# A change to a kernel

A Trainium2 kernel in raw Bass. Each change is traced through the code before it is run; then its result is given, and at the end why.

## The inputs

The reference program's inputs, by name, type and shape:

~~~text
L0_attn_x: float32 [4, 1024, 512]
L0_attn_norm1_w: float32 [512]
L0_attn_wq: float32 [512, 256]
L0_attn_wk: float32 [512, 256]
L0_attn_wv: float32 [512, 512]
L0_attn_w_ig: float32 [512, 8]
L0_attn_b_ig: float32 [8]
L0_attn_w_fg: float32 [512, 8]
L0_attn_b_fg: float32 [8]
L0_attn_w_og: float32 [512, 512]
L0_attn_mh_w: float32 [512]
L0_attn_w_out: float32 [512, 512]
L0_attn_norm2_w: float32 [512]
L0_attn_w_gate: float32 [512, 2048]
L0_attn_w_up: float32 [512, 2048]
L0_attn_w_down: float32 [2048, 512]
L0_ffn_lut: float32 [16]
L0_ffn_gate_idx: int32 [1376, 512]
L0_ffn_up_idx: int32 [1376, 512]
L0_ffn_down_idx: int32 [512, 1376]
~~~

## The kernel

This version passes the check below. Parts that the changes do not touch are left out, as marked.

~~~python
import concourse.bass as bass
from concourse import mybir
from contextlib import ExitStack
import numpy as np
P = 128
D = 512
KT = D // P
H = 8
DQ = 32
DV = 64
VS = DV + 1
G = 2
HG = H // G
BATCH, SEQ = 4, 1024
TOK = 512
NB = TOK // P
HALVES = SEQ // TOK
# ... lines 18 to 24 left out
UNITS = NB * G
# ... lines 26 to 78 left out
class Steps:
    def __init__(self, sem, per_pass, names, credit=0, ahead=0):
        self.sem, self.per_pass, self.names, self.credit, self.ahead = sem, per_pass, names, credit, ahead
    def of(self, at, k, name):
        n = len(self.names)
        step = self.names.index(name) + 1
        b, half = at
        const = (half * self.per_pass) * n + step + self.credit + self.ahead * n
        if isinstance(k, int):
            const, k = const + k * n, None
        value = b * (HALVES * self.per_pass * n) + const
        return value if k is None else value + k * n
    def before(self, at):
        return self.of(at, 0, self.names[0]) - 1
class FirstAhead(Steps):
    def __init__(self, sem, per_pass, names, early, credit=0):
        Steps.__init__(self, sem, per_pass, names, credit)
# ... lines 96 to 103 left out
class Tiles:
    def __init__(self, sems, per_pass, done):
        self.gate = Steps(sems["pe_gate"], per_pass, ["done"], credit=done)
        self.up = Steps(sems["pe_up"], per_pass, ["done"], credit=2 + done)
        self.down = Steps(sems["pe_down"], per_pass, ["done"], credit=2 + done)
        self.tanh = Steps(sems["act_tanh"], per_pass, ["done"], credit=done)
        self.hid = Steps(sems["act_hid"], per_pass, ["hi"], credit=done)
        self.gated = Steps(sems["vec_gate"], per_pass, ["done"], credit=1 + done)
        self.hm = Steps(sems["vec_hm"], per_pass, ["done"], credit=1 + done)
        self.low = Steps(sems["pool_hid"], per_pass, ["lo"], credit=1 + done)
def program(nc, x, w_attn, w_gates, norm1, b_gates, mh_w, norm2, w_mlp, lut, idx, out):
# ... lines 115 to 117 left out
    with ctx:
        def sb(name, shape, dt=f32):
            return ctx.enter_context(nc.sbuf_tensor(name, shape, dt))
        def sem(name):
            return ctx.enter_context(nc.semaphore(name))
        mlp_parts = nc.dram_tensor("mlp_parts", (NM, P, 6 * D), f32, kind="Internal").ap()
# ... lines 124 to 129 stand in the diff
        with nc.sbuf_tensor("look_w", [P, 16, D], f32) as look_w:
            pass
        with nc.sbuf_tensor("raw_mlp", [P, 4, 4 * D], f32) as raw_mlp:
            pass
        WVO = [sb(f"vo_w_{s}", [P, 2, KT, D], f32r) for s in ("hi", "lo")]
        WO = [sb(f"out_w_{s}", [P, KT, D], f32r) for s in ("hi", "lo")]
        WG = sb("gates_w", [P, KT, 2, 2 * H], f32r)
        with nc.sbuf_tensor("va_second", [P, NB * H * VS], f32) as va_second:
# ... lines 138 to 140 left out
        with nc.sbuf_tensor("first_rows", [P, 12, D], f32) as first_rows:
            pass
        W3 = sb("gud", [P, 2, 3, 2, D], f32r)
        XN = [sb(f"xn_{i}", [P, NB, D]) for i in range(2)]
        XH = [[sb(f"act{i}_{s}", [P, KT, TOK], f32r) for s in ("hi", "lo")] for i in range(2)]
        th = sb("th", [P, TOK])
        hm = sb("hm", [P, TOK])
# ... lines 148 to 154 stand in the diff
        ar = sb("ar", [P, HG, P])
        ex = sb("ex", [P, HG, P])
        ct = sb("ct", [P, HG, P])
        vw = sb("vw", [P, 2, HG, VS])
        tt = sb("tt", [P, HG, VS])
        hr = sb("hr", [P, H, VS])
        hn = sb("hn", [P, H, DV])
        kv = sb("kv", [P, G, HG, VS])
        kvc = sb("kvc", [P, G, VS])
        MX = sb("MX", [P, H, P], f32r)
        AL = sb("AL", [P, TOK], f32r)
        mhl = sb("mhl", [P, TOK])
# ... lines 167 to 202 left out
        def ah(at):
            flat = (hr if here(at, SECOND) else hn)[0:H, :, :].rearrange("p a b -> p (a b)")
            return flat[:, 0:TOK].bitcast(f32r)
        def qn(at, i):
            if here(at, SECOND):
                return th[:, i % 2 * H * DQ:(i % 2 + 1) * H * DQ]
            return vw[:, :, :, :].rearrange("p a b c -> p (a b c)")[:, i % 2 * H * DQ:(i % 2 + 1) * H * DQ]
        def va_(at):
# ... lines 211 to 218 stand in the diff
        ix = raw_gu[:, 0, :].rearrange("p (a n) -> p a n", a=2).bitcast(i32)
        yz = raw_gu[:, 1, :].rearrange("p (a n) -> p a n", a=2)
        xn_first = first_rows[:, 0:NB, :]
        ar2, ex2, ct2, qbd2 = [first_rows[:, NB + i, :].rearrange("p (h n) -> p h n", h=HG) for i in range(4)]
# ... lines 223 to 229 left out
        ACC = [ctx.enter_context(nc.psum_tensor(f"acc{i}", [P, D], f32)) for i in range(NB)]
        GB = ctx.enter_context(nc.psum_tensor("gate_bank", [P, TOK], f32))
        UB = ctx.enter_context(nc.psum_tensor("up_bank", [P, TOK], f32))
        A = ctx.enter_context(nc.psum_tensor("bank_a", [P, TOK], f32))
        B = ctx.enter_context(nc.psum_tensor("bank_b", [P, TOK], f32))
        AB = [B, A]
# ... lines 236 to 252 left out
        ld_wg = sem("ld_wg")
        ld_wr = [sem(f"ld_wr{i}") for i in range(2)]
# ... lines 255 to 260 stand in the diff
        look_b0 = sem("look_b0")
        look_act = sem("look_act")
# ... lines 263 to 282 left out
        pe_unit = FirstAhead(sem("pe_unit"), UNITS, ["exponents", "scores", "values", "state"], 2, credit=1)
        pe_hoT = Steps(sem("pe_hoT"), NB, ["done"])
        pe_out = Steps(sem("pe_out"), NB, ["done"])
        pe_h2T = Steps(sem("pe_h2T"), NB, ["done"])
# ... lines 287 to 293 stand in the diff
        act_hoT = Steps(sem("act_hoT"), NB, ["hi"])
        act_h2T = Steps(sem("act_h2T"), NB, ["hi"])
        act_xT = Steps(sem("act_xT"), NB, ["hi"], ahead=NB)
        ROWS = ["natural", "summed", "scaled", "biased", "m0", "g0", "cum", "a", "a_hi", "a_lo", "max", "m_hi", "m_lo",
# ... lines 298 to 303 stand in the diff
        vec_x1 = Steps(sem("vec_x1"), NB, ["x1", "stats", "mv", "ms", "ms2"])
        vec_h2 = Steps(sem("vec_h2"), NB, ["done"])
        vec_h2S = Steps(sem("vec_h2S"), NB, ["scaled"])
        vec_h2T = Steps(sem("vec_h2T"), NB, ["lo"], credit=1)
# ... lines 308 to 310 left out
        vec_xT = Steps(sem("vec_xT"), NB, ["lo"], ahead=NB)
        vec_out = Steps(sem("vec_out"), NB, ["done"], credit=1)
        pool_mx = Steps(sem("pool_mx"), NB, ["done"], credit=1)
        act_qbd = Steps(sem("act_qbd"), UNITS, ["h0", "h1", "h2", "h3"])
        pool_vw = Steps(sem("pool_vw"), UNITS, ["done"])
# ... lines 316 to 318 left out
        vec_rest = Steps(sem("vec_rest"), 2 * NB, ["done"], credit=1 - BATCH * HALVES * 2 * NB)
# ... lines 320 to 329 left out
        MLP = Tiles(tile_sems, NM, 0)
        GHO = Tiles(tile_sems, NF, BATCH * HALVES * (NM - NF))
        POOL_CONSTS = 14
        IDENT_DONE = 3
        FIRST, SECOND, TAIL = (0, 0), (0, 1), (BATCH, 0)
        def here(at, place):
            return isinstance(at[0], int) and at == place
        def previous(at):
            return at[0], at[1] - 1
# ... lines 339 to 376 left out
        def pick(at, u, even, odd):
            return odd if here(at, FIRST) and u % 2 else even
        def xt_bank(at, i):
            return ACC[2 + i % 2] if here(at, FIRST) else (B, A, GB, UB)[i]
        def ho_bank(at, i):
# ... lines 382 to 387 stand in the diff
            return WQ[s] if kind == 0 else WVO[s][:, kind - 1, :, :] if kind < 3 else WO[s]
        def loads(of, at, t):
# ... lines 390 to 392 left out
            done = BATCH * HALVES * (NM - NF) // 2
# ... lines 394 to 397 left out
        def tiles_left(e, steps, at):
            if not here(at, FIRST):
                e.wait_ge(steps.sem, steps.before(previous(at)))
        def wait(e, steps, at, k, name="done"):
            e.wait_ge(steps.sem, steps.of(at, k, name))
        block = ctx.enter_context(nc.Block())
        @block.sync
        def _(sp):
# ... lines 406 to 413 left out
            for dst, src in ((n1[:], norm1), (lt[:], lut), (n2[:], norm2), (gb[:], b_gates)):
                sp.dma_start(dst, src).then_inc(ld_const, 16)
            sp.dma_start(raw_dn[:, 0:KT * 2 * H], w_gates).then_inc(ld_wg, 16)
            def load_w(kind):
                for z in range(2):
                    dst = XN[1][:, 2 * z:2 * z + 2, :].rearrange("p k n -> p (k n)") if kind == 1 else raw_gu[:, z, :]
                    sp.dma_start(dst, w_attn[2 * kind + z]).then_inc((ld_wv if kind == 1 else ld_wr)[z], 16)
# ... lines 421 to 428 left out
            def load_mlp(m):
                dst = raw_part(m).rearrange("p g n -> p (g n)")
                sp.dma_start(dst, w_mlp[m]).then_inc(ld_mlp[m % 4], 16)
# ... lines 432 to 441 left out
            def load_gu(of, at, t):
                z = slot(of, at, t)
                sp.wait_ge(of.up.sem, of.up.of(at, t, "done") - 2)
                src = (mlp_parts if of is MLP else ghost_parts)[t, :, 0:4 * D]
                sp.dma_start(W3[:, z, 0:2, :, :].rearrange("p g z n -> p (g z n)").bitcast(f32), src).then_inc(ld_gu[z], 16)
            def load_dn(of, at, t):
                z = slot(of, at, t)
                sp.wait_ge(of.down.sem, of.down.of(at, t, "done") - 2)
                src = (mlp_parts if of is MLP else ghost_parts)[t, :, 4 * D:6 * D]
                sp.dma_start(W3[:, z, 2, :, :].rearrange("p z n -> p (z n)").bitcast(f32), src).then_inc(ld_dn[z], 16)
# ... lines 452 to 462 left out
            def store_xt(n, parts):
                for s in range(2):
                    src = parts[s][:, :, :].rearrange("p k n -> p (k n)").bitcast(f32)
                    if isinstance(n, int):
                        dst = xt_parts[n, s]
                    else:
                        dst = xt_parts[bass.ds(n, 1), s].rearrange("a p n -> (a p) n")
                    sp.dma_start(dst, src).then_inc(st_xt, 16)
# ... lines 471 to 476 stand in the diff
            sp.dma_start(xn_first, rows_of(x, TOK)).then_inc(ld_x[1], 16)
# ... lines 478 to 482 left out
            load_w(3)
# ... lines 484 to 489 stand in the diff
            wait(sp, pe_v, SECOND, NB - 1)
# ... lines 491 to 497 left out
            def tiles(at):
                b, half = at
                mb = previous(at)
# ... lines 501 to 506 stand in the diff
                            store_dn(t - 1)
                        if 1 <= t and t + 3 < NM:
                            load_mlp(t + 3)
                    elif t + 1 < NM:
                        load_gu(MLP, mb, t + 1)
                    elif here(at, TAIL):
# ... lines 513 to 518 left out
                    if t == 0 and not here(at, SECOND):
                        wait(sp, vec_out, previous(mb), NB - 1)
                        sp.sem_inc(sp_passed, 1)
                        first = (b * HALVES + half) * TOK + -2 * TOK
                        sp.dma_start(rows_of(mlp_rows, first), XN[1 - half][:]).then_inc(st_mlp[1 - half], 16)
                        if not here(at, TAIL):
                            pair_stored(sp, at, span_of(kind)[0] - 1)
                            sp.sem_inc(sp_passed, 1)
                            reload_vo(2)
# ... lines 528 to 533 stand in the diff
                            reload_vo(1)
                        upto = uppers_by(kind, t) if t == NM - 1 else uppers_by(kind, t - 1) if t else 0
# ... lines 536 to 538 left out
                    if here(at, TAIL):
# ... lines 540 to 544 left out
                    if t == 11:
                        wait(sp, vec_x1, at, NB - 1, "x1")
                        sp.sem_inc(sp_passed, 1)
                        sp.dma_start(rows_of(x1_rows, (b * HALVES + half) * TOK), XN[half][:]).then_inc(st_x1, 16)
# ... lines 549 to 566 left out
            sp.wait_ge(ld_vo[0], 32 + 32 * HALVES * (BATCH - 1))
            sp.wait_ge(ld_vo[1], 32 * HALVES * (BATCH - 1))
            sp.wait_ge(st_xt, 32 * (BATCH * HALVES - 1))
            sp.wait_ge(st_x1, 16 * BATCH * HALVES)
            blocks = [(BATCH + n // HALVES, n % HALVES) for n in range(BATCH * HALVES)]
            for n, at in enumerate(blocks):
                half = at[1]
                for t in range(NF):
# ... lines 575 to 587 left out
                    if t == 3:
                        if n:
                            wait(sp, vec_out, blocks[n - 1], NB - 1)
                            sp.dma_start(rows_of(out, (n - 1) * TOK), rest[1 - half]).then_inc(st_out[1 - half], 16)
# ... lines 592 to 597 left out
                    if t == 5:
                        sp.wait_ge(vec_rest.sem, vec_rest.before(at))
                        sp.dma_start(rest[2], rows_of(x1_rows, n * TOK)).then_inc(ld_rest[1], 16)
                    if t == 6:
# ... lines 602 to 604 left out
                        sp.dma_start(rest[3], rows_of(mlp_rows, n * TOK)).then_inc(ld_rest[2], 16)
# ... lines 606 to 613 left out
        def _(pe):
            pe.sem_inc(pe_unit.sem, 1)
            pe.sem_inc(MLP.up.sem, 2)
            pe.sem_inc(MLP.down.sem, 2)
            def split(dst, lhs, rhs, first=True, last=True):
                for k, (l, r) in enumerate(zip(lhs, rhs)):
                    for n, (a, c) in enumerate(((0, 0), (0, 1), (1, 0))):
                        mm = pe.matmul(dst, l[a], r[c], start=first and k == 0 and n == 0,
# ... lines 622 to 626 left out
            def toks(i):
                return slice(i * P, (i + 1) * P)
            def proj(at, n, begin=0, end=3 * KT):
# ... lines 630 to 639 left out
                elif n < 2:
                    wait(pe, vec_xT, previous(at), NB - 2 + n, "lo")
# ... lines 642 to 647 left out
                for c in range(begin, end):
                    k, (a, w) = c // 3, ((0, 0), (0, 1), (1, 0))[c % 3]
                    mm = pe.matmul(pj_bank(at, n)[:], XH[at[1]][a][:, k, toks(i)], w_part(w, kind)[:, k, :],
                                   start=c == 0, stop=c == 3 * KT - 1)
                if end == 3 * KT:
                    mm.then_inc((pe_qk, pe_v, pe_o)[kind].sem, 1)
            def transposes(dst, srcs, stage):
                for k, s in enumerate(srcs):
                    mm = pe.transpose(dst[:, k * P:(k + 1) * P], s, ident[:])
                mm.then_inc(stage.sem, 1)
# ... lines 658 to 664 stand in the diff
                           + [kn_(at)[:, i, g * P:(g + 1) * P] for g in range(G)], pe_qkT)
            def unit_1(at, u):
                j, g = u // G, u % G
# ... lines 668 to 672 left out
                elif here(at, FIRST):
                    if u >= 2:
                        wait(pe, vec_unit, at, u - 2, "heads")
                elif u >= 4 and u % 2 == 1 or u == 3:
                    wait(pe, vec_hoT, at, u // 2 - 1, "lo")
                else:
# ... lines 679 to 699 stand in the diff
                mm.then_inc(pe_unit.sem, 1)
            def unit_3(at, u):
                j, g = u // G, u % G
                wait(pe, vec_unit, at, u, "before")
                wait(pe, pool_vw, at, u)
                for h in range(HG):
                    mm = pe.matmul(pick(at, u, B, ACC[1])[h * DQ:(h + 1) * DQ, 0:VS], kn_(at)[:, j, g * P + h * DQ:g * P + (h + 1) * DQ],
                                   vw[:, u % 2, h, :], start=True, stop=True, tile_position=(0, h * DQ))
                mm.then_inc(pe_unit.sem, 1)
            def ho_T(at, i):
                wait(pe, vec_norm, at, i, "gated")
                if not here(at, FIRST):
                    wait(pe, vec_unit, at, min(2 * i + 2, UNITS - 1), "heads")
                elif i == 0:
                    wait(pe, vec_rows, SECOND, 0, "summed")
# ... lines 715 to 721 stand in the diff
                wait(pe, vec_hoT, at, NB - 1, "lo")
                if here(at, FIRST):
                    if i == 0:
                        wait(pe, vec_unit, at, UNITS - 1, "update")
                        wait(pe, act_v, SECOND, NB - 1)
                        pe.wait_ge(pool_w, 2)
                elif i == 0:
                    wait(pe, vec_unit, at, UNITS - 1, "update")
                elif i >= 2:
                    wait(pe, vec_x1, at, i - 2, "x1")
                split((ACC[i] if here(at, FIRST) else AB[i % 2])[:], [pair(XH[at[1]], S_, k, toks(i)) for k in range(KT)],
# ... lines 733 to 743 left out
            def x_T(at, i, src):
# ... lines 745 to 747 left out
                elif here(at, FIRST):
                    if i >= 2:
                        wait(pe, vec_xT, at, i - 2, "lo")
                elif i < 2:
                    wait(pe, vec_h2S, at, i + 2, "scaled")
                else:
                    wait(pe, MLP.gated if i == 2 else MLP.hm, previous(at), NM - 1)
                transposes(xt_bank(at, i), [src[:, i, k * P:(k + 1) * P] for k in range(KT)], pe_xT)
            def gate(of, at, t, act, stage=None):
                z = slot(of, at, t)
                if of is MLP and here(at, FIRST):
                    pe.wait_ge(mlp_lo[0], t + 1)
# ... lines 760 to 766 stand in the diff
                    if of is MLP:
                        wait(pe, vec_h2T, at, NB - 1, "lo")
                        if not stage:
                            wait(pe, vec_xT, at, NB - 1, "lo")
                    elif here(at, TAIL):
                        wait(pe, vec_xT, previous(at), NB - 1, "lo")
                    else:
                        n = (at[0] - BATCH) * HALVES + at[1]
                        pe.wait_ge(ld_xt[n % 2], 32 * ((n + 1) // 2))
                    pe.sem_inc(pe_passed, 1)
                split(GB[:], [(W3[:, z, 0, 0, toks(k)], W3[:, z, 0, 1, toks(k)]) for k in range(KT)],
# ... lines 778 to 786 left out
            def down(of, at, t, last):
# ... lines 788 to 800 left out
                wait(pe, of.low, at, t, "lo")
                for i in range(NB):
                    mm = pe.matmul(ACC[i][:], HH[1][:, toks(i)], W3[:, z, 2, 0, :], start=False, stop=t == last)
                mm.then_inc(of.down.sem, 1)
            def gates(at):
                if here(at, FIRST):
                    pe.wait_ge(vec_w, KT)
                wait(pe, vec_xT, previous(at), NB - 1, "lo")
# ... lines 809 to 811 left out
                for k in range(KT):
                    pe.matmul(UB[0:4 * H, :], WG[:, k, :, :], XH[at[1]][0][:, k, :], start=k == 0, stop=False)
                    mm = pe.matmul(UB[0:2 * H, :], WG[:, k, 0, :], XH[at[1]][1][:, k, :], start=False, stop=k == KT - 1)
                mm.then_inc(pe_gates.sem, 1)
            def natural(at):
                wait(pe, act_gates, at, 0, "logits")
                pe.sem_inc(pe_passed, 1)
                for i in range(NB):
                    mm = pe.transpose(UB[:, i * 4 * H:(i + 1) * 4 * H], gts(at)[:, toks(i)], ident[0:4 * H, 0:4 * H])
                mm.then_inc(pe_gates.sem, 1)
            def gate_rows(at):
                wait(pe, act_gates, at, 0, "log")
                if here(at, SECOND):
                    wait(pe, vec_hoT, FIRST, NB - 2, "lo")
                pe.sem_inc(pe_passed, 1)
                for i in range(NB):
                    mm = pe.transpose(UB[0:40, toks(i)], gt[:, i, :], ident[:])
                mm.then_inc(pe_gates.sem, 1)
            def factors(at):
# ... lines 831 to 835 left out
                for g in range(G):
                    c = NB * RW + g * NB
                    mm = pe.matmul(UB[:, c:c + NB], rep[:, g * HG:(g + 1) * HG, :], rwe[0:H, P - 1::P],
# ... lines 839 to 907 left out
            for u in range(UNITS):
                if u + 1 < UNITS:
                    unit_1(FIRST, u + 1)
                if u == 0:
                    gates(SECOND)
                elif u < 7:
# ... lines 914 to 922 stand in the diff
                if u in (3, 5, 7):
                    ho_T(FIRST, u // 2 - 1)
# ... lines 925 to 956 left out
        def _(act):
            def x_T(at, i):
                wait(act, pe_xT, at, i)
                if not here(at, PRE) and not here(at, FIRST):
                    wait(act, MLP.up, previous(at), NM - 1)
                act.activation(XH[1 - at[1] % 2][0][:, :, i * P:(i + 1) * P], xt_bank(at, i)[:].rearrange("p (k n) -> p k n", k=KT),
                               ACT.Copy).then_inc(act_xT.sem, 1)
            def tanh(of, at, t, stage=None):
# ... lines 965 to 967 left out
                act.wait_ge(of.hm.sem, of.hm.of(at, t, "done") - 1)
                act.activation(th[:], GB[:], ACT.Tanh, scale=0.5).then_inc(of.tanh.sem, 1)
            def hid(of, at, t):
                wait(act, of.hm, at, t)
                act.wait_ge(of.down.sem, of.down.of(at, t, "done") - 1)
                act.activation(HH[0][:], hm[:], ACT.Copy).then_inc(of.hid.sem, 1)
# ... lines 974 to 1046 left out
            def upper(at, n):
# ... lines 1048 to 1050 left out
                act.activation(pair[:, 0, :].bitcast(f32r), level_of(n, 2), ACT.Copy).then_inc(ghost_hi, 1)
# ... lines 1052 to 1059 left out
            def logits(at):
# ... lines 1061 to 1063 left out
                act.activation(gts(at)[:, :], UB[0:4 * H, :], ACT.Copy).then_inc(act_gates.sem, 1)
# ... lines 1065 to 1072 left out
            def gate_rows(at):
# ... lines 1074 to 1076 left out
                elif here(at, SECOND):
                    act.wait_ge(pe_unit.sem, pe_unit.before(at))
                else:
                    act.wait_ge(st_mlp[1 - at[1]], at[0] * 16)
                act.activation(rows(at)[1], UB[32:40, :], ACT.Copy).then_inc(act_gates.sem, 1)
            def a_high(at):
                wait(act, vec_rows, at, 0, "a_hi")
                act.activation(AL[64:64 + H, :], ah(at).bitcast(f32), ACT.Copy).then_inc(act_gates.sem, 1)
# ... lines 1085 to 1088 left out
            def qk(at, i):
# ... lines 1090 to 1094 left out
                elif not here(at, SECOND):
                    act.wait_ge(pe_unit.sem, pe_unit.before(at))
                act.activation(qn(at, i), bank[:, 0:H * DQ], ACT.Copy, scale=R1[:, 1, i:i + 1]).then_inc(act_qk.sem, 1)
# ... lines 1098 to 1107 stand in the diff
                    act.wait_ge(pool_ones, 1)
                act.activation(va_(at)[:, i * H * VS:(i + 1) * H * VS].rearrange("p (h d) -> p h d", h=H)[:, :, 0:DV],
                               pj_bank(at, NB + i)[:].rearrange("p (h d) -> p h d", h=H), ACT.Copy,
# ... lines 1111 to 1118 left out
            def front(at):
# ... lines 1120 to 1147 left out
                    o(at, i)
                if here(at, FIRST):
# ... lines 1150 to 1165 stand in the diff
                if u == 0:
                    wait(act, pe_gates, at, 0, "factors")
                act.activation(pick(at, u, ex, ex2)[:, :, :], pick(at, u, ar, ar2)[:, :, :], ACT.Exp).then_inc(act_unit.sem, 1)
            def ho_T(at, i):
                wait(act, pe_hoT, at, i)
                act.activation(XH[at[1]][0][:, :, i * P:(i + 1) * P], ho_bank(at, i)[:].rearrange("p (k n) -> p k n", k=KT),
                               ACT.Copy).then_inc(act_hoT.sem, 1)
            def units_first():
                at = SECOND
                qbd_(FIRST, 0)
# ... lines 1176 to 1181 stand in the diff
                        ho_T(FIRST, u // 2 - 2)
                    if u == 1:
                        logits(at)
                    if u == 2:
                        qk(at, 0)
# ... lines 1187 to 1194 stand in the diff
                        v(at, u - 6)
                ho_T(FIRST, 2)
# ... lines 1197 to 1203 left out
                for part in (0, 1):
                    mlp_hi_(0, part)
                exps(at)
                for i in range(NB):
# ... lines 1208 to 1210 left out
                    act.activation(XH[0][0][:, :, i * P:(i + 1) * P], ct[:, :, :] if i % 2 else qbd[:, :, :],
                                   ACT.Copy).then_inc(act_h2T.sem, 1)
# ... lines 1213 to 1215 left out
                for part in (0, 1):
                    mlp_hi_(1, part)
            def tiles(at):
                mb = previous(at)
                stage = None if here(at, TAIL) else at
                def h2_T(i):
                    wait(act, vec_h2S, at, i, "scaled")
# ... lines 1223 to 1230 stand in the diff
                        if here(at, SECOND) and t >= 2:
                            mlp_hi_(t, 1)
                    tanh(MLP, mb, t, stage)
                    if stage and t < UNITS:
# ... lines 1235 to 1242 left out
                    if looks(at) and not stage:
                        if t == 0:
                            act.wait_ge(ld_vo[0], 32 + 32 * HALVES * (BATCH - 1))
                            act.wait_ge(ld_vo[1], 32 * HALVES * (BATCH - 1))
# ... lines 1247 to 1254 stand in the diff
                        ho_T(at, NB - 1)
                    if looks(at):
# ... lines 1257 to 1264 left out
            with act.Fori(1, BATCH) as b:
                for half in range(HALVES):
# ... lines 1267 to 1278 left out
        def _(dve):
# ... lines 1280 to 1308 left out
            def gates_lo():
                for k in range(KT):
                    dve.wait_ge(act_w, k + 1)
                    dve.scalar_tensor_tensor(WG[:, k, 1, :], raw_dn[:, k * 2 * H:(k + 1) * 2 * H], n1[:, k:k + 1],
                                             WG[:, k, 0, :].bitcast(f32), ALU.mult, ALU.subtract).then_inc(vec_w, 1)
# ... lines 1314 to 1377 left out
                dve.wait_ge(of.low.sem, of.low.of(at, t, "lo") - 1)
# ... lines 1379 to 1400 left out
            def h2_scale(at, i):
# ... lines 1402 to 1405 left out
                dst = ct if i % 2 else qbd
                src = ACC[i] if here(at, FIRST) else AB[i % 2]
                dve.tensor_tensor(dst[:, :, :], src[:].rearrange("p (k n) -> p k n", k=KT),
                                  n2[:].unsqueeze(2).to_broadcast([P, KT, P]), ALU.mult).then_inc(vec_h2S.sem, 1)
            def h2_lo(at, i):
                dst = ct if i % 2 else qbd
# ... lines 1412 to 1420 left out
            def gate_sums(at):
                row.n[at[1]] = 0
                wait(dve, pe_gates, at, 0, "natural")
                both = UB[:, 0:NB * 4 * H].rearrange("p (i s n) -> p i s n", i=NB, s=2)
# ... lines 1425 to 1461 left out
            def gate_factors(at):
# ... lines 1463 to 1468 left out
                row(at, "keys", dve.tensor_tensor(rw[32:32 + H, :].rearrange(blocks, j=NB),
                                                  a_.rearrange(blocks, j=NB), end, ALU.subtract))
                row(at, "bound", dve.tensor_tensor(rw[64:64 + H, :], g_, mx[:, 1:], ALU.subtract))
                row(at, "carry", dve.tensor_copy(gcar[:], g_[:, TOK - 1:TOK]))
            def row_factors(at):
                wait(dve, pe_gates, at, 0, "factors")
                row(at, "factors", dve.tensor_copy(rn[:], UB[:, 0:NB * RW + G * NB]))
            def open_gate(at, i):
                wait(dve, act_o, at, i)
                if i == 0:
                    wait(dve, act_gates, at, 0, "exps")
                    wait(dve, vec_rows, at, 0, "factors")
                    if here(at, SECOND):
# ... lines 1482 to 1487 stand in the diff
                    ln_square(FIRST)
# ... lines 1489 to 1497 stand in the diff
                    x_T(FIRST, 1)
# ... lines 1499 to 1510 left out
            def unit_1(at, u):
                wait(dve, pe_unit, at, u, "exponents")
# ... lines 1513 to 1528 left out
            def weights(at, u):
                wait(dve, act_unit, at, u, "exp")
                wait(dve, pe_unit, at, u, "scores")
                dve.tensor_tensor(pick(at, u, ct, ct2)[:, :, :],
                                  pick(at, u, B, ACC[1])[:].rearrange("p (h n) -> p h n", h=HG),
                                  pick(at, u, ex, ex2)[:, :, :], ALU.mult).then_inc(vec_unit.sem, 1)
            def unit_2(at, u):
                j, g = u // G, u % G
                wait(dve, pe_unit, at, u, "values")
                if u:
                    wait(dve, vec_unit, at, u - 1, "state")
                dve.tensor_tensor(tt[:, :, :], pick(at, u, B, ACC[1])[:, 0:HG * VS].rearrange("p (h n) -> p h n", h=HG),
                                  factor(j, 0, g * HG, HG, VS), ALU.mult).then_inc(vec_unit.sem, 1)
                wait(dve, vec_unit, at, u, "before")
                dve.tensor_tensor(hr[:, g * HG:(g + 1) * HG, :],
                                  pick(at, u, A, ACC[0])[:].rearrange("p (h n) -> p h n", h=HG)[:, :, 0:VS],
                                  tt[:, :, :], ALU.add).then_inc(vec_unit.sem, 1)
            def unit_3(at, u):
                j, g = u // G, u % G
                wait(dve, pe_unit, at, u, "state")
# ... lines 1549 to 1553 left out
                dve.tensor_tensor(kv[:, g, :, :], kvc[:, g, :].unsqueeze(1).to_broadcast([P, HG, VS]),
                                  bdm[:].unsqueeze(2).to_broadcast([P, HG, VS]), ALU.mult).then_inc(vec_unit.sem, 1)
            def norm_1(at, j):
# ... lines 1557 to 1571 left out
                wait(dve, act_unit, at, min(2 * j + 2, UNITS - 1) if here(at, FIRST) else 2 * j + 1, "exp")
# ... lines 1573 to 1585 left out
            def ho_T(at, j):
                wait(dve, act_hoT, at, j, "hi")
                dve.tensor_tensor(XH[at[1]][1][:, :, j * P:(j + 1) * P], ho_bank(at, j)[:].rearrange("p (k n) -> p k n", k=KT),
                                  XH[at[1]][0][:, :, j * P:(j + 1) * P].bitcast(f32), ALU.subtract)\
                    .then_inc(vec_hoT.sem, 1)
            def clear_state(at):
                dve.wait_ge(pe_unit.sem, pe_unit.before(at))
                dve.memset(kv[:, :, :, :], 0.0).then_inc(vec_const, 1)
                dve.memset(kvc[:, :, :], 0.0).then_inc(vec_const, 1)
                dve.wait_ge(vec_const, at[0] * 2 + (9))
            def units_first():
                at = FIRST
                clear_state(at)
                unit_1(at, 0)
                for u in range(UNITS):
# ... lines 1601 to 1606 stand in the diff
                        norm_2(at, u // 2 - 1)
                    unit_2(at, u)
# ... lines 1609 to 1949 left out
~~~

## The check

Each version is built for the chip and then run in the instruction-level simulator with its race detector on. The run must end, and the outputs must be finite and agree with the reference within bounds. A version can fail by a data race, a semaphore race, a deadlock, NaN or inf, wrong values, a read of memory that it has not written, or a refusal by the build. The simulator fills memory that was never written with NaN and refuses most reads of bytes that still belong to an earlier tile.

## Change 1, to the kernel above

~~~diff
--- before.py
+++ after.py
@@ -124,6 +124,7 @@
         ghost_parts = nc.dram_tensor("ghost_parts", (NFP, P, 6 * D), f32, kind="Internal").ap()
         xt_parts = nc.dram_tensor("xt_parts", (BATCH * HALVES, 2, P, KT * TOK), f32, kind="Internal").ap()
         vo_parts = nc.dram_tensor("vo_parts", (2, 2, P, KT * D), f32, kind="Internal").ap()
+        qk_parts = nc.dram_tensor("qk_parts", (4, NB, P, G * P), f32, kind="Internal").ap()
         x1_rows = nc.dram_tensor("x1_rows", (BATCH * SEQ, D), f32, kind="Internal").ap()
         mlp_rows = nc.dram_tensor("mlp_rows", (BATCH * SEQ, D), f32, kind="Internal").ap()
         WQ = [sb(f"qk_w_{s}", [P, KT, D], f32r) for s in ("hi", "lo")]
@@ -148,7 +149,8 @@
         with nc.sbuf_tensor("kn_first", [P, NB, H * DQ], f32) as kn_first:
             pass
         HH = [sb(f"hidden_{s}", [P, TOK], f32r) for s in ("hi", "lo")]
-        qkT = sb("qkT", [P, 2, G, TOK])
+        qT = sb("qT", [P, G, TOK])
+        stack = sb("stack", [P, 2, 2, HG * P], f32r)
         kn = sb("kn", [P, NB, H * DQ])
         va = sb("va", [P, NB * H * VS + P - VS])
         qbd = sb("qbd", [P, HG, P])
@@ -211,8 +213,8 @@
             return va_second if here(at, SECOND) else va
         def kn_(at):
             return kn_first if here(at, FIRST) else kn
-        def qkT_of(at):
-            return qkT_first if here(at, FIRST) else qkT
+        def qT_of(at):
+            return qkT_first[:, 0, :, :] if here(at, FIRST) else qT
         qkT_first = first_rows[:, 8:12, :].rearrange("p (z g) n -> p z g n", z=2)
         rwe = ex[:, :, :].rearrange("p a b -> p (a b)")
         to = [th, hm]
@@ -255,6 +257,8 @@
         ld_wv = [sem(f"ld_wv{i}") for i in range(2)]
         ld_vo = [sem(f"ld_vo{i}") for i in range(2)]
         st_vo = sem("st_vo")
+        st_qk = sem("st_qk")
+        ld_qk = [sem(f"ld_qk{i}") for i in range(2)]
         ld_idx = [sem(f"ld_idx{i}") for i in range(2)]
         st_w = sem("st_w")
         st_pad = sem("st_pad")
@@ -287,7 +291,7 @@
         pe_xT = Steps(sem("pe_xT"), NB, ["done"], ahead=NB)
         act_gates = Steps(sem("act_gates"), 1, ["logits", "tanh_i", "tanh_f", "exp", "log", "f_rows", "a_hi", "exps0", "exps1", "exps"])
         act_qk = Steps(sem("act_qk"), NB, ["q", "k"])
-        act_qkT = Steps(sem("act_qkT"), NB, ["q", "k"])
+        act_qkT = Steps(sem("act_qkT"), NB, ["part", "done"])
         act_v = Steps(sem("act_v"), NB, ["done"])
         act_o = Steps(sem("act_o"), NB, ["done"])
         act_unit = Steps(sem("act_unit"), UNITS, ["exp"])
@@ -298,6 +302,7 @@
                 "inter", "keys", "bound", "carry", "factors"]
         vec_rows = Steps(sem("vec_rows"), 1, ROWS)
         vec_o = Steps(sem("vec_o"), NB, ["done"])
+        vec_qkT = Steps(sem("vec_qkT"), NB, ["lo"], credit=-NB)
         vec_unit = FirstAhead(sem("vec_unit"), UNITS, ["masked", "weights", "before", "heads", "update", "state"], 1)
         vec_norm = Steps(sem("vec_norm"), NB, ["size", "floor", "inverse", "divided", "squares", "sums", "mean", "scaled", "gated"])
         vec_hoT = Steps(sem("vec_hoT"), NB, ["lo"])
@@ -382,6 +387,10 @@
             return A if not here(at, FIRST) else UB if i < NB - 1 else GB
         def pj_bank(at, n):
             return ACC[2 + n % 2] if here(at, SECOND) and n < 2 * NB else AB[n % 2]
+        def stacked(at, chunks):
+            return at[0] * (HALVES * NB * 32) + ((at[1] - 1) * NB + chunks) * 32
+        def stack_loaded(at, u):
+            return at[0] * (HALVES * NB * 96) + ((at[1] - 1) * NB + u // 2 + 1) * 96
         def raw_w(kind, k):
             return XN[1][:, k, :] if kind == 1 else raw_gu[:, k // 2, (k % 2) * D:(k % 2 + 1) * D]
         def w_part(s, kind):
@@ -471,6 +480,22 @@
             def load_xt(n, s):
                 dst = XH[n % 2][s][:, :, :].rearrange("p k n -> p (k n)").bitcast(f32)
                 sp.dma_start(dst, xt_parts[n, s]).then_inc(ld_xt[n % 2], 16)
+            def store_qk(at, i):
+                wait(sp, vec_qkT, at, i, "lo")
+                for part in range(2):
+                    src = stack[:, i % 2, part, :].bitcast(f32).rearrange("p (z n) -> p z n", z=2)
+                    sp.dma_start(qk_parts[part::2, i].rearrange("z p n -> p z n"), src).then_inc(st_qk, 16)
+            def load_qk(at, u):
+                i, g = u // G, u % G
+                if u < 2:
+                    sp.wait_ge(st_qk, stacked(at, NB - 1 + u))
+                else:
+                    wait(sp, pe_unit, at, u - 2, "scores")
+                for r, parts in enumerate((slice(0, 3, 2), slice(0, 4, 3), slice(1, 3))):
+                    dst = stack[r * DQ:(r + 1) * DQ, u % 2, :, :].bitcast(f32).rearrange("d z (h n) -> d z h n", h=HG)
+                    src = qk_parts[parts, i, :, g * P:(g + 1) * P].rearrange("z (h d) n -> d z h n", h=HG)
+                    for z in range(2):
+                        sp.dma_start(dst[:, z], src[:, z]).then_inc(ld_qk[u % 2], 16)
             for kind in (0, 1):
                 load_w(kind)
             sp.dma_start(mhb[:], mh_w).then_inc(ld_mh, 16)
@@ -484,6 +509,10 @@
             store_vo(2)
             wait(sp, vec_xT, FIRST, NB - 1, "lo")
             store_xt(1, XH[1])
+            for i in range(NB):
+                store_qk(SECOND, i)
+            for u in range(2):
+                load_qk(SECOND, u)
             wait(sp, vec_norm, FIRST, NB - 1, "gated")
             sp.dma_start(XN[1][:], xn_first).then_inc(ld_copy, 16)
             sp.wait_ge(st_vo, 64)
@@ -501,6 +530,8 @@
                 kind = look_kind(at)
                 stored = span_of(kind)[0]
                 for t in range(NM):
+                    if not here(at, TAIL) and 1 <= t < UNITS - 1:
+                        load_qk(at, t + 1)
                     if here(at, SECOND):
                         store_gu(t)
                         if t:
@@ -528,6 +559,10 @@
                             wait(sp, vec_xT, mb, NB - 1, "lo")
                             sp.sem_inc(sp_passed, 1)
                             store_xt(b * HALVES + half, XH[half])
+                            for i in range(NB):
+                                store_qk(at, i)
+                            for u in range(2):
+                                load_qk(at, u)
                     if looks(at):
                         if t == NM - 1 and kind < 2:
                             sp.wait_ge(look_vec, in_vec(at, span_of(kind)[1] - 1, STEPS_V))
@@ -658,7 +693,9 @@
             def q_k_T(at, i):
                 wait(pe, act_qk, at, i, "k")
                 if i:
-                    wait(pe, act_qkT, at, i - 1, "k")
+                    wait(pe, act_qkT, at, i - 1, "done")
+                    if not here(at, FIRST):
+                        wait(pe, vec_qkT, at, i - 1, "lo")
                 else:
                     tiles_left(pe, MLP.gated, at)
                 transposes(GB, [qn(at, i)[:, g * P:(g + 1) * P] for g in range(G)]
@@ -679,21 +716,27 @@
                     wait(pe, vec_unit, at, u - 1, "heads")
                 pe.matmul(pick(at, u, A, ACC[0])[:], AL[:, toks(j)], MX[:, g * HG:(g + 1) * HG, :], start=True, stop=True)\
                     .then_inc(pe_unit.sem, 1)
-                wait(pe, act_qbd, at, u, "h3")
-                wait(pe, act_qkT, at, NB - 1, "k")
                 if here(at, FIRST):
+                    wait(pe, act_qbd, at, u, "h3")
+                    wait(pe, act_qkT, at, NB - 1, "done")
                     if u >= 2:
                         wait(pe, vec_unit, at, u - 2, "update")
-                elif u:
+                    pe.matmul(pick(at, u, B, ACC[1])[:], qkT_first[:, 1, g, toks(j)], pick(at, u, qbd, qbd2)[:, :, :],
+                              start=True, stop=True).then_inc(pe_unit.sem, 1)
+                    return
+                pe.wait_ge(ld_qk[u % 2], stack_loaded(at, u))
+                if u:
                     wait(pe, vec_unit, at, u - 1, "update")
-                pe.matmul(pick(at, u, B, ACC[1])[:], qkT_of(at)[:, 1, g, toks(j)], pick(at, u, qbd, qbd2)[:, :, :], start=True, stop=True)\
-                    .then_inc(pe_unit.sem, 1)
+                for h in range(HG):
+                    mm = pe.matmul(B[:, toks(h)], stack[0:3 * DQ, u % 2, 1, toks(h)], stack[0:3 * DQ, u % 2, 0, toks(h)],
+                                   start=True, stop=True)
+                mm.then_inc(pe_unit.sem, 1)
             def unit_2(at, u):
                 j, g = u // G, u % G
                 wait(pe, vec_unit, at, u, "weights")
                 if u >= 2:
                     wait(pe, vec_unit, at, u - 2, "state")
-                pe.matmul(pick(at, u, B, ACC[1])[:, 0:HG * VS], qkT_of(at)[:, 0, g, toks(j)], kv[:, g, :, :], start=True, stop=True)
+                pe.matmul(pick(at, u, B, ACC[1])[:, 0:HG * VS], qT_of(at)[:, g, toks(j)], kv[:, g, :, :], start=True, stop=True)
                 for h in range(HG):
                     c = (j * H + g * HG + h) * VS
                     mm = pe.matmul(pick(at, u, A, ACC[0])[:, h * P:h * P + VS], pick(at, u, ct, ct2)[:, h, :], va_(at)[:, c:c + VS], start=True, stop=True)
@@ -715,7 +758,8 @@
                 elif i < NB - 1:
                     wait(pe, vec_hoT, at, i - 1, "lo")
                 else:
-                    wait(pe, act_qkT, SECOND, NB - 1, "k")
+                    wait(pe, act_qkT, SECOND, NB - 1, "done")
+                    wait(pe, vec_qkT, SECOND, NB - 1, "lo")
                 f = hn[:, :, :].rearrange("p h d -> p (h d)")
                 transposes(ho_bank(at, i), [f[:, k * P:(k + 1) * P] for k in range(KT)], pe_hoT)
             def out_proj(at, i):
@@ -760,7 +804,8 @@
                 else:
                     pe.wait_ge(ld_gu[z], loads(of, at, t))
                 if t == 0 and stage:
-                    wait(pe, act_qkT, stage, NB - 1, "k")
+                    wait(pe, act_qkT, stage, NB - 1, "done")
+                    wait(pe, vec_qkT, stage, NB - 1, "lo")
                 else:
                     wait(pe, of.gated, at, t - 1)
                 if t == 0:
@@ -914,9 +959,9 @@
                     proj(SECOND, u - 1, 0, 9)
                 if u == 2:
                     natural(SECOND)
+                unit_2(FIRST, u)
                 if 3 <= u < 7:
                     q_k_T(SECOND, u - 3)
-                unit_2(FIRST, u)
                 if 0 < u < 7:
                     proj(SECOND, u - 1, 9)
                 unit_3(FIRST, u)
@@ -1098,10 +1143,15 @@
                 act.activation(kn_(at)[:, i, :], bank[:, H * DQ:], ACT.Copy, scale=R1[:, 0, i:i + 1]).then_inc(act_qk.sem, 1)
             def qkT_(at, i):
                 wait(act, pe_qkT, at, i)
-                for z in range(2):
-                    act.activation(qkT_of(at)[:, z, :, i * P:(i + 1) * P],
-                                   GB[:, z * G * P:(z + 1) * G * P].rearrange("p (g n) -> p g n", g=G),
-                                   ACT.Copy).then_inc(act_qkT.sem, 1)
+                both = GB[:, :].rearrange("p (z g n) -> p z g n", z=2, g=G)
+                if here(at, FIRST):
+                    for z in range(2):
+                        act.activation(qkT_first[:, z, :, i * P:(i + 1) * P], both[:, z], ACT.Copy).then_inc(act_qkT.sem, 1)
+                    return
+                if i >= 2:
+                    act.wait_ge(st_qk, stacked(at, i - 1))
+                act.activation(stack[:, i % 2, 0, :], GB[:], ACT.Copy).then_inc(act_qkT.sem, 1)
+                act.activation(qT[:, :, i * P:(i + 1) * P], both[:, 0], ACT.Copy).then_inc(act_qkT.sem, 1)
             def v(at, i):
                 wait(act, pe_v, at, i)
                 if i == 0 and here(at, SECOND):
@@ -1150,16 +1200,11 @@
                     weights_hi(3)
             def qbd_(at, u):
                 j, g = u // G, u % G
-                if here(at, FIRST):
-                    if u >= 2:
-                        wait(act, pe_unit, at, u - 2, "scores")
-                elif u:
-                    wait(act, pe_unit, at, u - 1, "scores")
-                else:
-                    wait(act, vec_h2T, previous(at), NB - 1, "lo")
-                wait(act, act_qkT, at, j, "q")
+                if u >= 2:
+                    wait(act, pe_unit, at, u - 2, "scores")
+                wait(act, act_qkT, at, j, "part")
                 for h in range(HG):
-                    act.activation(pick(at, u, qbd, qbd2)[:, h, :], qkT_of(at)[:, 0, g, j * P:(j + 1) * P], ACT.Copy,
+                    act.activation(pick(at, u, qbd, qbd2)[:, h, :], qkT_first[:, 0, g, j * P:(j + 1) * P], ACT.Copy,
                                    scale=bdm[:, h:h + 1]).then_inc(act_qbd.sem, 1)
             def unit(at, u):
                 wait(act, vec_unit, at, u, "masked")
@@ -1176,6 +1221,8 @@
                 qbd_(FIRST, 1)
                 for u in range(UNITS):
                     unit(FIRST, u)
+                    if u in (4, 5, 6, 7):
+                        qkT_(at, u - 4)
                     if u + 2 < UNITS:
                         qbd_(FIRST, u + 2)
                     if u in (4, 6):
@@ -1187,8 +1234,6 @@
                     if u == 3:
                         qk(at, 1)
                         gate_logs(at)
-                    if u in (4, 5, 6, 7):
-                        qkT_(at, u - 4)
                     if u in (4, 5):
                         qk(at, u - 2)
                     if u in (6, 7):
@@ -1223,8 +1268,6 @@
                     wait(act, pe_out, at, i)
                     act.activation(XH[at[1]][0][:, :, i * P:(i + 1) * P], ct[:, :, :] if i % 2 else qbd[:, :, :],
                                    ACT.Copy).then_inc(act_h2T.sem, 1)
-                if stage:
-                    qbd_(at, 0)
                 for t in range(NM):
                     if t:
                         hid(MLP, mb, t - 1)
@@ -1247,8 +1290,6 @@
                         look_up(at, PLANS[look_kind(at)][t][1])
                     if not stage:
                         continue
-                    if t + 1 < UNITS:
-                        qbd_(at, t + 1)
                     if t in (2, 4, 6):
                         ho_T(at, t // 2 - 1)
                     if t == 8:
@@ -1482,6 +1523,10 @@
                         dve.wait_ge(st_x1, 16)
                 dve.scalar_tensor_tensor(og(at[1])[:, i, :], to[i % 2][:], 1.0, mhb[:], ALU.add, ALU.mult)\
                     .then_inc(vec_o.sem, 1)
+            def qkT_lo(at, i):
+                wait(dve, act_qkT, at, i, "part")
+                dve.tensor_tensor(stack[:, i % 2, 1, :], GB[:], stack[:, i % 2, 0, :].bitcast(f32), ALU.subtract)\
+                    .then_inc(vec_qkT.sem, 1)
             def front(at):
                 gate_sums(at)
                 if here(at, FIRST):
@@ -1489,9 +1534,15 @@
                     ln_apply(FIRST, xn_first, 1)
                     weights_lo(2)
                 else:
+                    qkT_lo(at, 0)
+                    qkT_lo(at, 1)
                     dve.wait_ge(st_mlp[1 - at[1]], at[0] * 16)
                 gate_sum(at)
+                if not here(at, FIRST):
+                    qkT_lo(at, 2)
                 gate_maxima(at)
+                if not here(at, FIRST):
+                    qkT_lo(at, 3)
                 gate_factors(at)
                 if here(at, FIRST):
                     x_T(FIRST, 0)
@@ -1601,6 +1652,8 @@
                     if u + 1 < UNITS:
                         unit_1(at, u + 1)
                     weights(at, u)
+                    if u in (4, 5, 6, 7):
+                        qkT_lo(SECOND, u - 4)
                     if u in (2, 4, 6):
                         norm_1(at, u // 2 - 1)
                     if u in (3, 5, 7):
~~~

### Trace

1. Hunks in order.
   - Adds DRAM `qk_parts` (4, 4, 128, 256).
   - `qkT` (8192 B per partition) becomes `qT` (4096 B) plus `stack` [P,2,2,512] f32r (8192 B).
   - `qkT_of` becomes `qT_of`.
   - New semaphores `st_qk`, `ld_qk[0..1]` and `vec_qkT` (credit -4). `act_qkT` steps are renamed "part", "done".
   - `stacked` and `stack_loaded` compute counts.
   - SP gains `store_qk` and `load_qk`, called for SECOND and inside `tiles`.
   - PE: `q_k_T`, `ho_T` and `gate` gain `vec_qkT` waits. Scores become four 96-row matmuls into B. `unit_2` of FIRST moves ahead of `q_k_T`.
   - ACT: `qkT_` writes `stack` hi and `qT`; `qbd_` stays for FIRST only; `qkT_` moves earlier.
   - DVE: `qkT_lo` is added in `front` and `units_first`.

2. Space. Growth is 4096 B per partition. The left-out allocations prevent a total, so no finding rests on it. The semaphore count grows by four, and that total cannot be formed either.

3. Are the stored parts what the loads expect? GB holds q in columns 0–255 and k in 256–511. `qk_parts[part::2, i]` puts q hi, q lo, k hi, k lo at 0, 1, 2, 3. The load slices give (0,2), (0,3), (1,2): qhi·khi, qhi·klo, qlo·khi on row bands 0–31, 32–63, 64–95. Band d of head h comes from partition 32h+d through "z (h d) n -> d z h n", so the 96-row product is the compensated per-head score. The old block-diagonal q gave the same per-head dot product if `bdm` is a 0/1 mask; the line that fills it is left out.

4. Are the matmuls legal? lhsT is `stack[0:96, u%2, 1, toks(h)]` and rhs is part 0, both f32r. The four outputs occupy disjoint 128-column slices of B, each `start=True, stop=True`. The Trainium skill's PSUM page says a starting matmul clears the bank's bits and not its data. Nothing accumulates across these four, so all slices survive.

5. Counts. `vec_qkT.of(SECOND, i)` = 4+1-4+i = i+1, as DVE's first `qkT_lo` calls require. `stacked(SECOND, n)` = 32n, matching two stores of 16 per chunk; at (1,0) it is 128+32n. `stack_loaded(SECOND, u)` = 96(u//2+1), matching six loads of 16 per unit on its parity semaphore; at (1,0), u=0 it is 768-384+96 = 480 after 384. The values agree with the issued totals.

6. Can `units_first` deadlock? At u=4, ACT does `unit(FIRST,4)` and then `qkT_(SECOND,0)`, needing PE's `q_k_T(0)` from u=3, which follows `unit_2(FIRST,3)`. DVE does `weights(4)` and then `qkT_lo(0)`. PE at u=4 does `unit_2(4)`, then `q_k_T(1)`, which waits for done 0 and lo 0. At u=6 ACT needs chunk 0 stored, and SP needs only lo 0 after `store_xt(1)`. No cycle appears in these lines. The later `front` order on ACT and PE is left out.

7. Ordering of `qT` and of stack reuse across halves. PE's "done" wait in `gate` at t=0 precedes use of `qT`. New ACT writes of chunks 0 and 1 follow `pe_qkT`, which follows the earlier scores in PE program order; the skill says matmuls complete in that order. Loads for u≥2 wait for "scores" of u-2, so the slot is free. Replacing the score matmul outside FIRST removes the only printed reader of `qbd` on PE there, so its waits go with it.

8. Does anything guard reuse of a stack slot while its store runs? For chunk 2, ACT does `act.wait_ge(st_qk, stacked(at, i - 1))`, value 32 for SECOND. Chunk 0's two stores raise `st_qk` by 32, and so do chunk 1's. Has chunk 1's store been held back? ACT reaches this wait after `pe_qkT` 2, and `q_k_T(2)` waits for `vec_qkT` 1. That same count releases `store_qk(SECOND, 1)` on SP, which waits on nothing about chunk 0's landing. Four DMAs worth 64 can therefore be in flight on one semaphore against a wait for 32.

9. Does queue order rescue this? The skill's DMA page says completion is not FIFO per issuing engine, and that with two DMAs in flight on one semaphore, early increments of the later fill the count of the earlier. Value 32 may be 24 from chunk 0 and 8 from chunk 1. ACT could then overwrite slot 0 while chunk 0 is still being read.

10. The same shape occurs in `load_qk(SECOND, 0)`: SP has issued all four stores (128 in total) and waits for `stacked(at, 3)` = 96. Chunk 3's increments can supply part of the 96 while chunk 2's store from slot 0 still reads it. The u=1 wait for 128 is a full total and sound. Both faulty waits return in every later half, at 160 and 224 for (1,0). By contrast `ld_qk`, `st_mlp` and `st_out` are split by parity.

11. GB readers. After "part", DVE reads GB in `qkT_lo` while ACT reads GB for `qT`, with no order between them. The skill says ScalarE-read with VectorE-read on one bank and quadrant collides on the chip. Whether a read against a read is reported by the check is not shown, so this ranks second; it would count as a bank conflict.

12. Weighing. Layout, counts and startup order hold. The waits on `st_qk` at 32 and 96 are ambiguous because later stores on the same semaphore are already released, and no printed line removes that. A data race on the slot is its consequence, and the GB double read is a lesser candidate. The forecast is a semaphore race on `st_qk`, met first at chunk 2 of SECOND.

Verdict before the run: it fails with a semaphore race (chance of passing: 24 in 100).

### Result

The version failed with a data race.

~~~text
PsumBankConflict: PSUM bank conflict (core 0): DVE READ(gate_bank) and the earlier Activation READ(gate_bank) both use PSUM bank 4, partitions 0-31, and nothing orders them: the earlier instruction is Activation instruction #104 and engine DVE is only synchronized with Activation instructions through #103.
Prior Instruction I-10511 : ACT Activation out=[dt.float32@qT_set:[[1024, 128], [512, 2], [1, 128]]] in=[dt.float32@gate_bank_set:[[512, 128], [1, 256]], 0, 1, 0] func=ActivationFunctionType.Copy  update:S[act_qkT]++1
Current Instruction I-13124 : DVE TensorTensor wait:S[act_qkT]>=9 out=[dt.float32r@stack_set+512:[[2048, 128], [1, 512]]] in=[dt.float32@gate_bank_set:[[512, 128], [1, 512]], dt.float32@stack_set:[[2048, 128], [1, 512]]] op=AluOpType.subtract  update:S[vec_qkT]++1
~~~

## Trying a fix

Step 11 found this: Activation #104 fills `qT` from bank 4, while `qkT_lo` waits only for `act_qkT` 9, the "part" of #103. DVE must wait for "done". Steps 8 to 10 found the related `st_qk` slip, cured by ordering the stores.

~~~diff
--- before.py
+++ after.py
@@ -483,4 +483,6 @@
             def store_qk(at, i):
                 wait(sp, vec_qkT, at, i, "lo")
+                if i:
+                    sp.wait_ge(st_qk, stacked(at, i))
                 for part in range(2):
                     src = stack[:, i % 2, part, :].bitcast(f32).rearrange("p (z n) -> p z n", z=2)
@@ -1525,5 +1527,5 @@
                     .then_inc(vec_o.sem, 1)
             def qkT_lo(at, i):
-                wait(dve, act_qkT, at, i, "part")
+                wait(dve, act_qkT, at, i, "done")
                 dve.tensor_tensor(stack[:, i % 2, 1, :], GB[:], stack[:, i % 2, 0, :].bitcast(f32), ALU.subtract)\
                     .then_inc(vec_qkT.sem, 1)
~~~

"done" is 10 for the first chunk and covers both ACT reads of GB, whose second read needs nothing from DVE. On SP, each chunk's stores now follow the full count of the earlier chunks, so waits for 32 and 96 are unambiguous, and no semaphore is added. The remaining risks are a deadlock or missing guard in the left-out `front` orders, and values never compared so far. Passing is somewhat likelier than not. Chance of passing: 66 in 100.

The patched version passed the check.

The pass confirms that no bank conflict is left in the run. "done" adds only the order the bank needs. The `st_qk` wait answers a separate fault, not one related to the bank conflict. It was not tested alone and no message named its fault, so it is not proven by a run; it gives up overlap between stores of successive chunks, though these use different slots. It also covers ACT's wait at 64, which the forecast leaves out. The patched version was not run on a chip.

## Why change 1 failed

Two engines' accesses to one PSUM bank and quadrant need an order between them, two reads included; the Trainium skill's PSUM page says so. Before the change ACT alone read GB here, and PE waited for "k", its last copy. On trn2 that page measured ScalarE-read with VectorE-read as `PSUM_COLLISION` on 20 of 20 executes, with mostly wrong data for colliding readers. This kernel was not run on a chip.

The trace in hindsight. Step 11 found the pair of unordered reads. It went wrong in ranking it second because a report of a read against a read "is not shown", although the page it cites counts such reads as collisions. Step 12 repeated the error. The order of chunks also pointed the other way: GB is exposed at chunk 0, while the `st_qk` doubt begins with ACT's wait at chunk 2.

The `st_qk` fault in steps 8 to 10 recounts correctly as far as it goes: 32 and 96 for SECOND, 160 and 224 for (1,0). Steps 10 and 12 missed a third such wait: ACT's for chunk 3, at 64 for SECOND and 192 for (1,0). By then `q_k_T(3)` has waited for chunk 2's "lo", which also releases chunk 2's stores, so their increments could fill the count while chunk 1's store still reads slot 1.

No run reported this fault. The first run stopped at the bank conflict, so whether the check would have reported it is not shown. In the patched version every later increment is ordered after the ones counted, at all three waits.

To carry over. When a change adds a second reader of a PSUM bank on another engine, check that something orders, in one direction or the other, every pair of the two engines' accesses that share a 32-partition quadrant of that bank. A wait for the step that produced the other operand need not do so, and on trn2 two reads collide too.
